# A change to a kernel

A Trainium2 kernel in raw Bass. Each change is traced through the code before it is run; then its result is given, and at the end why.

## The inputs

From the reference program:

~~~python
kernel_name = 'mk_lm_tower_d1_tok_ids512_r4_189e75'
~~~

The reference program's inputs, by name, type and shape:

~~~text
x: int32 [128, 128]
L0_tok_weight: float32 [12500, 128]
L0_tok_num_value: int32 [12500]
L0_tok_is_num: bool [12500]
L0_attn_Wq: float32 [128, 512]
L0_attn_Wkv: float32 [128, 1024]
L0_attn_scale: float32 [8]
L0_attn_mix_pre: float32 [8, 8]
L0_attn_mix_post: float32 [8, 8]
L0_attn_Wout: float32 [512, 128]
L0_attn_bout: float32 [128]
L0_ffn_Wr_sp: float32 [128, 8]
L0_ffn_br_sp: float32 [8]
L0_ffn_Wr_fq: float32 [128, 8]
L0_ffn_br_fq: float32 [8]
L0_ffn_Ws1: float32 [128, 512]
L0_ffn_bs1: float32 [512]
L0_ffn_Ws2: float32 [512, 128]
L0_ffn_bs2: float32 [128]
L0_ffn_W1_sp: float32 [8, 128, 512]
L0_ffn_b1_sp: float32 [8, 512]
L0_ffn_W2_sp: float32 [8, 512, 128]
L0_ffn_b2_sp: float32 [8, 128]
L0_ffn_W1_fq: float32 [8, 128, 512]
L0_ffn_b1_fq: float32 [8, 512]
L0_ffn_W2_fq: float32 [8, 512, 128]
L0_ffn_b2_fq: float32 [8, 128]
~~~

## The kernel

This version passes the check below. Parts that the changes do not touch are left out, as marked.

~~~python
from contextlib import ExitStack
import concourse.bass as bass
from concourse import mybir
F32 = mybir.dt.float32
F32R = mybir.dt.float32r
BF16 = mybir.dt.bfloat16
I32 = mybir.dt.int32
U8 = mybir.dt.uint8
ALU = mybir.AluOpType
ACT = mybir.ActivationFunctionType
X_AXIS = mybir.AxisListType.X
P = 128
VOCAB, D = 12500, 128
B, N = 128, 128
TILES = B * N // P
H, DH = 8, 64
HD = H * DH
HC = HD // P
# ... lines 19 to 21 left out
ROWS = E * CAP
BANKS = 2
RE = BANKS * E
EPS = 1e-5
# ... lines 26 to 30 left out
PI_BELOW = 3.1415925
HEAD = 8
ZERO_ROWS = 10
FILLS = ROWS // P // ZERO_ROWS
DROPPED = 1 << 20
# ... lines 36 to 41 stand in the diff
RING = EACH
BATCH = 8
LATE = TILES - 2 * BATCH
VR = VOCAB // P
REST = VOCAB - VR * P
VS = VR + 1
VC = 8
CHUNKS = -(-VS // VC)
def need(eng, sem, count, most=None):
    if isinstance(count, int):
        if most is not None:
            count = min(count, most)
        if count <= 0:
            return
    eng.wait_ge(sem, count)
def need_apart(eng, sem, count):
    need(eng, sem, count)
    if not isinstance(count, int):
        eng.nop(nofuse=True)
class Chain:
    def __init__(self, eng, sem):
        self.eng, self.sem, self.n, self.at = eng, sem, 0, None
    def inc(self, ins):
        self.n += 1
        ins.then_inc(self.sem, 1)
    def wait(self, apart=False):
        if self.at is None:
            self.eng.wait_ge(self.sem, self.n)
        else:
            i, first, per, before = self.at
            self.eng.wait_ge(self.sem, i * per + (self.n - first * per))
            if apart:
                self.eng.nop(nofuse=True)
    def __call__(self, ins):
        self.inc(ins)
        self.wait()
    def enter(self, i, first, per):
        self.at = (i, first, per, self.n)
    def leave(self, rounds):
        _, _, per, before = self.at
        assert self.n - before == per, (self.n - before, per)
        self.n = before + per * rounds
        self.at = None
def pipelined(eng, step, body, first, last, lead, end, chain=None, per=0):
# ... lines 86 to 100 left out
def build(nc, x, weight, num_value, is_num, Wq, Wkv, scale, mix_pre, mix_post, Wout, bout,
# ... lines 102 to 104 left out
    sent = [nc.dram_tensor(f"sent_{b}", (ROWS, WIDE), F32).ap() for b in ("sp", "fq")]
    turned = nc.dram_tensor("turned", (TILES // 4, P, 4 * P), F32).ap()
    answers = [nc.dram_tensor(f"answers_{b}", (B * N, D), F32).ap() for b in ("sp", "fq")]
    with ExitStack() as whole:
        def keep(name, shape, dt=F32):
            return whole.enter_context(nc.sbuf_tensor(name, shape, dt))
        ident = keep("ident", [P, P])
        h_sb = keep("h_sb", [P, TILES * D])
        ids = keep("ids", [P, B], I32)
        gates = keep("gates", [P, TILES * BANKS])
        x2 = keep("x2", [P, 16, WIDE])
        to_row = [keep(f"to_row{k}", [P, BATCH * BANKS], I32) for k in range(2)]
# ... lines 117 to 122 stand in the diff
        with ExitStack() as s:
            zeros = s.enter_context(nc.sbuf_tensor("zeros", [P, ZERO_ROWS, WIDE], F32))
            s_zeroed = s.enter_context(nc.semaphore("s_zeroed"))
            C = RouterConstants(lambda n, shape, dt=F32: s.enter_context(nc.sbuf_tensor(n, shape, dt)))
            mats = {n: s.enter_context(nc.sbuf_tensor(n, [P, H * D], F32R))
                    for n in ("M_hi", "M_lo", "N_hi", "N_lo")}
            masked = [s.enter_context(nc.sbuf_tensor(f"masked{k}", [P, H * N], F32)) for k in range(2)]
            off_diag = s.enter_context(nc.sbuf_tensor("off_diag", [P, N], I32))
# ... lines 131 to 142 stand in the diff
        self.power, self.var = sb("power", [P, 8]), sb("var", [P, 8])
        self.wr, self.br_b, self.bout_b = sb("wr", [P, RE]), sb("br_b", [P, RE]), sb("bout_b", [P, D])
        self.tri = sb("tri", [P, P], BF16)
        self.ones = sb("ones", [P, P], BF16)
        self.rank, self.rank_i = sb("rank", [P, E]), sb("rank_i", [P, E], I32)
        self.chosen = sb("chosen", [P, (BATCH + 1) * RE], BF16)
        self.carry = sb("carry", [P, RE])
        self.mv1 = [sb(f"mv1_{k}", [P, 4, 2]) for k in range(2)]
# ... lines 151 to 157 left out
def load_expert(sp, weights, e, slot, sem):
# ... lines 159 to 166 left out
    for dst, one in zip((slot.w1[:, :], slot.b1_c[:, :], slot.w2[:, :, :], slot.b2_b[:, :]), src):
        sp.dma_start(dst, one, allow_slow_non_contiguous=True).then_inc(sem, 16)
def split_expert(nc, dve, slot, s_hi, s_lo, count):
    nc.vector.tensor_copy(slot.w1_hi[:, :], slot.w1[:, :]).then_inc(s_hi, 1)
    dve.wait_ge(s_hi, count)
    nc.vector.tensor_tensor(slot.w1_lo[:, :], slot.w1[:, :], slot.w1_hi[:, :].bitcast(F32), ALU.subtract).then_inc(s_lo, 1)
def setup(nc, x, weight, num_value, is_num, Wq, Wkv, scale, mix_pre, mix_post, Wout,
# ... lines 174 to 180 left out
    with ExitStack() as s:
        def sb(name, shape, dt=F32):
            return s.enter_context(nc.sbuf_tensor(name, shape, dt))
        def pb(name, width):
            return s.enter_context(nc.psum_tensor(name, [P, width], F32))
        def sem(name):
            return s.enter_context(nc.semaphore(name))
# ... lines 188 to 220 left out
        S = {n: sem("s_" + n) for n in names}
# ... lines 222 to 228 left out
        def _(pool):
# ... lines 230 to 238 left out
            rows = freq_i[:, :].rearrange("q (r d) -> q r d", r=VC)
# ... lines 240 to 291 left out
        def _(sp):
# ... lines 293 to 323 left out
        def _(act):
# ... lines 325 to 335 left out
            def remix(c):
                for g in range(H):
                    ins = nc.scalar.activation(mixed[:, HC + c, g * D:(g + 1) * D], mix_src[:, HC + c, :], ACT.Copy,
# ... lines 339 to 377 left out
        def _(pe):
# ... lines 379 to 384 left out
            def angles(c):
# ... lines 386 to 389 left out
                for at in range(0, n * D, 512):
                    w = min(512, n * D - at)
                    ins = nc.tensor.matmul(ps_a[c % 2][:, at:at + w], numT[:, c * P:(c + 1) * P], freq[:, at:at + w],
                                           start=True, stop=True)
                ins.then_inc(S["angle"], 1)
            def turn(k):
# ... lines 396 to 400 left out
                for c in range(HC):
                    src = wq[:, c * P:(c + 1) * P] if k == 0 else wkv[:, (k - 1) * HD + c * P:(k - 1) * HD + (c + 1) * P]
                    ins = nc.tensor.transpose(ps_t[:, c * P:(c + 1) * P], src, ident[:, :])
# ... lines 404 to 415 left out
            def product(w, c, half):
# ... lines 417 to 424 left out
                ins = nc.tensor.matmul(dst, (wkT, wvT)[w][:, c, :], mixed[:, w * HC + c, half * 512:(half + 1) * 512],
# ... lines 426 to 428 left out
            for c in range(4):
                ins = number_rows(c)
# ... lines 431 to 433 left out
            for c in range(4, CHUNKS):
                ins = number_rows(c)
# ... lines 436 to 447 left out
        def _(dve):
# ... lines 449 to 467 left out
            for part_of, whole in ((slice(0, CHUNKS - 1), slice(0, VC)), (slice(CHUNKS - 1, CHUNKS), slice(0, last))):
                n = VC if part_of.start == 0 else last
                src = num_f[:, part_of.start * VC:part_of.start * VC + (part_of.stop - part_of.start) * n].rearrange("p (c r) -> p c r", r=n)
                nc.vector.tensor_tensor(num_hl[:, part_of, whole, 1], src, num_hl[:, part_of, whole, 0].bitcast(F32),
                                        ALU.subtract).then_inc(S["num_f"], 1)
            link.inc(nc.vector.tensor_copy(mask[:, 0:VR], isn[:, 0:VR]))
            link.inc(nc.vector.tensor_copy(mask[:, VR:VS], rest_isn[:, 0:1]))
            link.wait()
            dve.wait_ge(S["weights"], 16 * 7)
            nc.vector.tensor_copy(idx_f[:, :], idx_i[:, :]).then_inc(S["coef"], 1)
            nc.vector.tensor_scalar(mixes[:, 0, :], pre[:, :], sc[:, 0:1], None, ALU.mult).then_inc(S["coef"], 1)
            def reduce(c):
                w = rows_of(c) * D
                a, t, out = ps_a[c % 2][:, 0:w], turns[c % 2][:, 0:w], angle[c % 3][:, 0:w]
                dve.wait_ge(S["whole"], c + 1)
                link(nc.vector.scalar_tensor_tensor(a, t, -TWO_PI_HI, a, ALU.mult, ALU.add))
                nc.vector.scalar_tensor_tensor(out, t, -TWO_PI_LO, a, ALU.mult, ALU.add).then_inc(S["reduced"], 1)
# ... lines 485 to 505 left out
            for half, src in enumerate((ps_t, ps_c)):
                at = slice(half * 512, (half + 1) * 512)
                dve.wait_ge(S["hi"], 2 + half)
                link.inc(nc.vector.tensor_tensor(mats["N_lo"][:, at], src[:, :], mats["N_hi"][:, at].bitcast(F32), ALU.subtract))
            link.wait()
def send(nc, sent, x2, to_row, t, b, sem):
    c = (t % BATCH) * BANKS + b
    nc.gpsimd.indirect_dma_start(
# ... lines 514 to 520 stand in the diff
    with ExitStack() as s:
        def sb(name, shape, dt=F32):
            return s.enter_context(nc.sbuf_tensor(name, shape, dt))
        def pb(name, cols):
            return s.enter_context(nc.psum_tensor(name, [P, cols], F32))
        def sem(name):
            return s.enter_context(nc.semaphore(name))
        chosen, carry, rank, mv1, mv2, var = C.chosen, C.carry, C.rank, C.mv1, C.mv2, C.var
        got_all = sb("got", [P, 8, D])
        got = [got_all[:, k, :] for k in range(8)]
        gi = [sb(f"gi{k}", [P, 4], I32) for k in range(2)]
        x1 = [sb(f"x1_{k}", [P, 2 * D]) for k in range(2)]
        xT_hi = sb("xT_hi", [P, 4, 2 * N], F32R)
        xT_lo = sb("xT_lo", [P, 4, 2 * N], F32R)
        w_hi = [sb(f"w_hi{k}", [P, 2, H, N], F32R) for k in range(2)]
        w_lo = [sb(f"w_lo{k}", [P, 2, H, N], F32R) for k in range(2)]
# ... lines 537 to 545 left out
        rstd = [sb(f"rstd{k}", [P, 8]) for k in range(2)]
# ... lines 547 to 556 left out
        over = sb("over", [P, BATCH * BANKS])
        ps_s = pb("ps_s", H * N)
        ps_ut = pb("ps_ut", H * D)
        ps_w = [pb(f"ps_w{k}", 512) for k in range(2)]
        ps_x = pb("ps_x", 512)
# ... lines 562 to 571 stand in the diff
        s_got = [sem(f"a_got{k}") for k in range(8)]
        s_sent = [sem(f"a_sent{k}") for k in range(8)]
        s_kept = [sem(f"a_kept{k}") for k in range(2)]
        block = s.enter_context(nc.Block(no_gpsimd_drain=True))
        def live(i, k):
            return not isinstance(i, int) or 0 <= BODY * i + k < TILES
        def tile(i, k):
# ... lines 579 to 586 stand in the diff
            return i * (BODY // 4) + k // 4
        def batch(i, k):
            return i * (BODY // BATCH) + k // BATCH
        def landed(i, k):
            return (i * (BODY // 8) + k // 8 + 1) * 16
        @block.sync
        def _(sp):
            load_expert(sp, bank, 0, first, first.loaded)
            W1, b1, W2, _ = shared
            sp.dma_start(bs1_c[:, :], b1.rearrange("(c p) -> p c", p=P), allow_slow_non_contiguous=True).then_inc(S["head_w"], 16)
            for b in range(BANKS):
                z_t = sent[b].rearrange("(p n r) d -> n p (r d)", p=P, r=ZERO_ROWS)
                for n in range(FILLS):
                    sp.wait_ge(S["scored"], b * FILLS + n + 1)
                    sp.dma_start(z_t[n], zeros[:, :, :].rearrange("p r d -> p (r d)")).then_inc(s_zeroed, 16)
            def clear(n):
                a_t = answers[n // CLEARS].rearrange("(p n r) d -> n p r d", p=P, r=CLEAR_ROWS)
                sp.dma_start(a_t[n % CLEARS], zeros[:, 0:CLEAR_ROWS, 0:D]).then_inc(s_cleared, 16)
            for q in range(QUADS):
                sp.wait_ge(S["x2T"], q + 1)
                sp.dma_start(turned[q], x2T[q % 2][:, :]).then_inc(s_kept[q % 2], 16)
                clear(q)
                if q == QUADS - 3:
                    sp.wait_ge(S["x_made"], GROUPS)
                    sp.wait_ge(S["resid"], TILES)
                    sp.dma_start(ws1, W1.rearrange("p (f c) -> p f c", f=FC)).then_inc(S["head_w"], 16)
# ... lines 613 to 618 stand in the diff
            def step(i, k):
                j = k % 4
                if live(i, k - 2):
                    need(pool, S["rtot"], tile(i, k - 1))
                    need(pool, S["turned"], tile(i, k - 3))
                    nc.gpsimd.tensor_tensor(prob[k % 2][:, :].rearrange("p (g j) -> p g j", g=H),
                                            expd[k % 2][:, :].rearrange("p (g j) -> p g j", g=H),
                                            rtotal[k % 2][:, :].unsqueeze(2).to_broadcast([P, H, N]),
                                            ALU.mult).then_inc(S["normed"], 1)
                if live(i, k + 10):
                    if (k + 10) % 4 == 0:
                        q = quad(i, k + 10)
                        if (not isinstance(i, int)) or q >= 2:
                            for b in range(4):
                                pool.wait_ge(s_got[(k + 10 + b) % 8], landed(i, k + 2 + b))
                        link(nc.gpsimd.tensor_copy(gi[((k + 10) // 4) % 2][:, :], ids[:, bass.ds(tile(i, k + 10), 4)]))
                    need(pool, S["x_made"], group(i, k + 2) + 1)
                    need_apart(pool, S["resid"], tile(i, k + 3))
                    nc.gpsimd.indirect_dma_start(
# ... lines 638 to 650 stand in the diff
                    need(pool, S["x2"], group(i, k - 12), GROUPS)
                    if not isinstance(i, int):
                        pool.nop(nofuse=True)
                    m1, m2 = mv1[(k // 4 + 1) % 2], mv2[(k // 4) % 2]
                    link.inc(nc.gpsimd.tensor_scalar(var[:, 0:4], m1[:, :, 1], 1.0, EPS, ALU.mult, ALU.add))
                    link(nc.gpsimd.tensor_scalar(var[:, 4:8], m2[:, :, 1], 1.0, EPS, ALU.mult, ALU.add))
                    nc.gpsimd.tensor_tensor(rstd[(k // 4) % 2][:, :], var[:, :], C.power[:, :], ALU.pow).then_inc(S["rstd"], 1)
                if live(i, k - 20):
                    t = k - 20
                    if isinstance(i, int) and t == 0:
                        pool.wait_ge(s_zeroed, 16 * BANKS * FILLS)
# ... lines 662 to 666 left out
            for k in range(8):
                pool.wait_ge(s_sent[k], TILES // 16 * 64 - 32)
        @block.tensor
        def _(pe):
            def step(i, k):
# ... lines 672 to 674 left out
                    need(pe, S["h1"], tile(i, k - 4), TILES)
# ... lines 676 to 681 left out
                    need(pe, S["h1"], tile(i, k - 4), TILES)
# ... lines 683 to 700 left out
                if live(i, k - 3):
# ... lines 702 to 705 left out
                    mm.then_inc(S["turned"], 1)
                if k % 2 and live(i, k + 3):
# ... lines 708 to 713 left out
                    mm.then_inc(S["x_turned"], 1)
                if live(i, 2 * (k // 2 + 1)):
                    m = k // 2 + 1
                    need(pe, S["xlo"], group(i, 2 * m) + 1)
                    for q in (2 * (k % 2), 2 * (k % 2) + 1):
# ... lines 719 to 725 left out
                        mm.then_inc(S["w_made"], 1)
                if live(i, k - 4):
                    need(pe, S["turn_out"], tile(i, k - 3))
                    need(pe, S["u_out"], tile(i, k - 3))
                    need(pe, S["h1"], tile(i, k - 4))
# ... lines 731 to 737 left out
                    mm.then_inc(S["pv"], 1)
                if live(i, k - 3):
# ... lines 740 to 743 left out
                    for n, (lhs, rhs) in enumerate(((hi, "N_hi"), (hi, "N_lo"), (lo, "N_hi"))):
                        for half in range(2):
                            mm = nc.tensor.matmul(ps_ut[:, half * 512:(half + 1) * 512], lhs,
                                                  mats[rhs][:, half * 512:(half + 1) * 512], start=(n == 0), stop=(n == 2))
                    mm.then_inc(S["u_made"], 1)
                if j == 2 and live(i, k - 10):
                    need(pe, S["x2"], group(i, k - 10) + 2)
                    need(pe, S["xlo"], group(i, k + 2) + 1, GROUPS)
# ... lines 752 to 758 stand in the diff
                        need(pe, S["u_out"], TILES)
                        for b in range(2):
                            c = (n % 2) * 512 + b * P
                            mm = nc.tensor.transpose(ps_ut[:, c:c + P], x1[n % 2][:, b * D:(b + 1) * D], ident[:, :])
                        mm.then_inc(S["head_turned"], 1)
                    if 0 <= n - 1 < HEAD:
                        m = n - 1
                        pe.wait_ge(S["head_xlo"], m + 1)
                        pe.wait_ge(S["copied"], TILES)
# ... lines 768 to 774 left out
                    if 0 <= n - 2 < HEAD:
                        m = n - 2
                        pe.wait_ge(S["head_gelu"], m + 1)
                        need(pe, S["head_out"], m - 1)
                        for b in range(2):
                            for f in range(FC):
# ... lines 781 to 786 stand in the diff
            def step(i, k):
                j = k % 4
                def exps(heads):
                    for g in heads:
                        ins = nc.scalar.activation(expd[(k - 1) % 2][:, g * N:(g + 1) * N],
                                                   masked[(k - 1) % 2][:, g * N:(g + 1) * N], ACT.Exp,
# ... lines 793 to 797 left out
                    need(act, S["pv"], tile(i, k - 5))
# ... lines 799 to 810 left out
                    need(act, S["turned"], tile(i, k - 2))
                    need(act, S["pv"], tile(i, k - 4))
                    nc.scalar.activation(probT[(k - 3) % 2][:, :], ps_ut[:, :], ACT.Copy).then_inc(S["turn_out"], 1)
                if live(i, 2 * (k // 2 + 1)):
                    m = k // 2 + 1
                    for q in (2 * (k % 2), 2 * (k % 2) + 1):
                        need(act, S["w_made"], group(i, 2 * m) * 4 + q + 1)
                        need(act, S["scored"], tile(i, 2 * m) - 2)
                        nc.scalar.activation(w_hi[m % 2][:, :, 2 * q:2 * q + 2, :].rearrange("p b g j -> p g b j"),
                                             ps_w[q % 2][:, :].rearrange("p (g b j) -> p g b j", g=2, b=2),
                                             ACT.Copy).then_inc(S["w_hi"], 1)
                if k % 2 and live(i, k + 3):
                    m = group(i, k + 3)
                    need(act, S["x_turned"], m + 1)
                    need(act, S["u_made"], tile(i, k + 3) - 6)
                    nc.scalar.activation(xT_hi[:, ((k + 3) // 2) % 4, :], ps_x[:, 0:2 * N], ACT.Copy).then_inc(S["xhi"], 1)
                if live(i, k - 1):
                    exps(range(3, 8)).then_inc(S["expd"], 1)
# ... lines 829 to 835 stand in the diff
                        nc.scalar.activation(xT_hi[:, n % 4, :], ps_ut[:, (n % 2) * 512:(n % 2) * 512 + GROUP],
                                             ACT.Copy).then_inc(S["head_xhi"], 1)
                    if 0 <= n - 1 < HEAD:
                        m = n - 1
                        act.wait_ge(S["head_up"], m + 1)
                        act.wait_ge(S["normed"], TILES)
                        need(act, S["head_down"], m - 1)
                        for f in range(FC):
                            ins = nc.scalar.activation(hidden(expd[m % 2], f), hidden(ps_s, f), ACT.Gelu, bias=bs1_c[:, f:f + 1])
                        ins.then_inc(S["head_gelu"], 1)
            pipelined(act, step, BODY, FIRST, LAST, LEAD, END)
        @block.vector
        def _(dve):
            link = Chain(dve, S["chain"])
            def by_expert(t):
# ... lines 851 to 856 stand in the diff
                    need(dve, S["expd"], tile(i, k - 1))
                    need(dve, S["normed"], tile(i, k - 3))
                    nc.vector.reciprocal(rtotal[k % 2][:, :], total[(k - 2) % 4][:, :]).then_inc(S["rtot"], 1)
                if j == 0 and live(i, k - 12):
                    c = (k - 12) % BATCH * RE
                    need(dve, S["logit"], quad(i, k - 12) + 1)
                    nc.vector.tensor_tensor(logits[:, c:c + 4 * RE].rearrange("p (t e) -> p t e", t=4),
                                            ps_o[:, LOGIT_COL + c:LOGIT_COL + c + 4 * RE].rearrange("p (t e) -> p t e", t=4),
                                            C.br_b[:, :].unsqueeze(1).to_broadcast([P, 4, RE]), ALU.add).then_inc(S["logit_out"], 1)
                if k % BATCH == 2 and live(i, k - 18):
                    need(dve, S["cum"], batch(i, k - 18) + 1)
                    nc.vector.tensor_tensor(counts[:, :].rearrange("p (t e) -> p t e", e=RE),
                                            ps_o[:, CUM_COL:CUM_COL + (BATCH + 1) * RE].rearrange("p (t e) -> p t e", e=RE),
                                            carry[:, :].unsqueeze(1).to_broadcast([P, BATCH + 1, RE]), ALU.add).then_inc(S["cum_out"], 1)
# ... lines 871 to 883 left out
                if live(i, 2 * (k // 2 + 1)):
                    m = k // 2 + 1
                    for q in (2 * (k % 2), 2 * (k % 2) + 1):
                        need(dve, S["w_hi"], group(i, 2 * m) * 4 + q + 1)
                        dst, hi = (w[m % 2][:, :, 2 * q:2 * q + 2, :].rearrange("p b g j -> p g b j") for w in (w_lo, w_hi))
                        nc.vector.tensor_tensor(dst, ps_w[q % 2][:, :].rearrange("p (g b j) -> p g b j", g=2, b=2),
                                                hi.bitcast(F32), ALU.subtract).then_inc(S["w_lo"], 1)
                next(route, None)
# ... lines 892 to 898 stand in the diff
                        a = ((t // 4) % 2, t % 4)
                        mean, rs = mv2[a[0]][:, a[1], 0:1], rstd[a[0]][:, 4 + a[1]:5 + a[1]]
                        ins = nc.vector.tensor_scalar(x2[:, t % 16, 0:D], h_sb[:, bass.ds(tile(i, t) * D, D)], mean, rs,
                                                      ALU.subtract, ALU.mult)
                    ins.then_inc(S["x2"], 1)
                    if j == 2:
                        q0 = (k - 10) % 16
                        link.inc(nc.vector.tensor_copy(x2[:, q0:q0 + 4, D], C.token[:, bass.ds(tile(i, k - 10), 4)]))
                        n2 = norm2[:, bass.ds(tile(i, k - 10) * 2, 8)].rearrange("p (t c) -> p t c", c=2)
# ... lines 908 to 923 stand in the diff
                if live(i, k - 4):
                    hk = h_sb[:, bass.ds(tile(i, k - 4) * D, D)]
                    need(dve, S["pv"], tile(i, k - 3))
                    need(dve, S["resid"], tile(i, k - 3))
                    nc.vector.tensor_tensor(hk, ps_o[:, 0:D], hk, ALU.add).then_inc(S["h1"], 1)
# ... lines 929 to 938 stand in the diff
                if k % 2 and live(i, k + 3):
                    need(dve, S["xhi"], group(i, k + 3) + 1)
                    c = ((k + 3) // 2) % 4
                    nc.vector.tensor_tensor(xT_lo[:, c, :], ps_x[:, 0:2 * N], xT_hi[:, c, :].bitcast(F32), ALU.subtract).then_inc(S["xlo"], 1)
                if live(i, k - 4):
                    link.wait(apart=True)
                    ins = nc.vector.bn_aggr(mv2[((k - 4) // 4) % 2][:, k % 4, :], stat[4 + j][:, :])
                    if j == 3:
                        ins.then_inc(S["stat2"], 1)
# ... lines 948 to 951 left out
                def head_norm(n):
                    need(dve, S["head_turned"], n - 1)
                    for b in range(2):
                        t = 2 * n + b
                        ins = nc.vector.tensor_scalar(x1[n % 2][:, b * D:(b + 1) * D], h_sb[:, t * D:(t + 1) * D],
                                                      norm2[:, 2 * t:2 * t + 1], norm2[:, 2 * t + 1:2 * t + 2],
                                                      ALU.subtract, ALU.mult)
                    ins.then_inc(S["head_made"], 1)
# ... lines 960 to 966 stand in the diff
                        nc.vector.tensor_copy(ws1_hi, ws1).then_inc(S["head_hi"], 1)
                        head_norm(0)
                        dve.wait_ge(S["head_hi"], 1)
                        link.inc(nc.vector.tensor_tensor(ws1_lo, ws1, ws1_hi.bitcast(F32), ALU.subtract))
                    if n + 1 < HEAD:
                        head_norm(n + 1)
                    if n < HEAD:
                        dve.wait_ge(S["head_xhi"], n + 1)
                        nc.vector.tensor_tensor(xT_lo[:, n % 4, :], ps_ut[:, (n % 2) * 512:(n % 2) * 512 + GROUP],
                                                xT_hi[:, n % 4, :].bitcast(F32), ALU.subtract).then_inc(S["head_xlo"], 1)
                    if 0 <= n - 2 < HEAD:
# ... lines 978 to 980 left out
                        nc.vector.tensor_tensor(h, ps_w[m % 2][:, 0:GROUP], h, ALU.add).then_inc(S["head_out"], 1)
            def router(i, k):
                at = k % BATCH
                if not live(i, k - 16 - at):
                    return
                if at == 0:
# ... lines 987 to 989 left out
                    link.wait()
                    link.inc(nc.vector.tensor_tensor(by_expert(work2), by_expert(logits), over_experts(top), ALU.is_equal))
                    nc.vector.tensor_tensor(by_expert(work), by_expert(logits), over_experts(top), ALU.subtract).then_inc(S["gate_in"], 1)
                    yield
                    link.wait()
                    link.inc(nc.vector.tensor_tensor(by_expert(work2), by_expert(work2),
                                                     rank[:, :].unsqueeze(1).to_broadcast([P, BATCH * BANKS, E]), ALU.mult))
                if at == 1:
                    link.wait()
                    link.inc(nc.vector.tensor_reduce(key[:, :], by_expert(work2), X_AXIS, ALU.max))
                    yield
                    link.wait()
                    nc.vector.tensor_tensor(by_expert(chosen)[:, 0:BATCH * BANKS, :], rank[:, :].unsqueeze(1).to_broadcast([P, BATCH * BANKS, E]),
                                            over_experts(key), ALU.is_equal).then_inc(S["chosen"], 1)
                if at == 2:
# ... lines 1005 to 1008 left out
                    link.wait()
# ... lines 1010 to 1014 left out
                if at == 3:
                    link.wait()
# ... lines 1017 to 1019 left out
                    link.wait()
                    link.inc(nc.vector.scalar_tensor_tensor(slot[:, :], place[:, :], float(CAP), key[:, :], ALU.min, ALU.add))
                    c = tile(i, k - 19) * BANKS
                    link.inc(nc.vector.scalar_tensor_tensor(gates[:, bass.ds(c, BATCH * BANKS)], place[:, :], CAP + 0.5, gate[:, :],
                                                            ALU.is_lt, ALU.mult))
                    yield
                    link.wait()
# ... lines 1027 to 1033 stand in the diff
    BODY = 2 * EACH
    PAIRS = ALL // BODY
# ... lines 1036 to 1049 stand in the diff
        ps_x = [s.enter_context(nc.psum_tensor(f"ex_ps_x{k}", [P, 512], F32)) for k in range(2)]
        ps_h = [s.enter_context(nc.psum_tensor(f"ex_ps_h{k}", [P, FC, G], F32)) for k in range(2)]
        ps_o = [s.enter_context(nc.psum_tensor(f"ex_ps_o{k}", [P, 512], F32)) for k in range(2)]
        S = {n: sem(n) for n in ("turned", "xhi", "xlo", "up", "gelu", "down", "out", "late")}
# ... lines 1054 to 1060 stand in the diff
        def group(i, k):
            return i * BODY + k
        def expert(i, k):
            return i * 2 + k // EACH
        def side(k):
# ... lines 1066 to 1078 left out
        def _(sp):
            bs2 = banks[BANKS][3]
            sp.dma_start(bs2_b[:, :], bs2.rearrange("(o d) -> o d", o=1).to_broadcast([P, D])).then_inc(s_bs2, 16)
            def step(i, k, bank):
                a = k + 4
                if opening(i, a):
                    need(sp, S["w_lo"], expert(i, a) - 1)
                    need_apart(sp, S["down"], group(i, a) - EACH)
# ... lines 1087 to 1093 stand in the diff
                        sp.wait_ge(S["late"], 16 * LATES)
                    src = sent[b][bass.ds((group(i, a) - b * GROUPS) * G, G), :]
                    sp.dma_start(rows[a % RING][:, :, :], src.rearrange("(s p) d -> p s d", p=P)).then_inc(s_in[a % RING], 16)
            looped(sp, step)
            for a in range(BACK):
                at = slice(a % 2 * G, (a % 2 + 1) * G)
                sp.dma_start(xT[a][:, :], turned[(HEAD + a) // 2, :, at]).then_inc(s_x[a], 16)
        @block.tensor
        def _(pe):
            def step(i, k, bank):
                if live(i, k + 1):
                    c, r = (k + 1) % 2, (k + 1) % RING
                    pe.wait_ge(s_in[r], (ring(i, k + 1) + 1) * 16)
# ... lines 1107 to 1109 left out
                    mm.then_inc(S["turned"], 1)
# ... lines 1111 to 1132 left out
        def _(act):
            def step(i, k, bank):
                if live(i, k + 1):
# ... lines 1136 to 1138 left out
                    nc.scalar.activation(xT_hi[c][:, :], ps_x[c][:, 0:G], ACT.Copy).then_inc(S["xhi"], 1)
                if live(i, k):
# ... lines 1141 to 1143 left out
                    for f in range(FC):
                        ins = nc.scalar.activation(hid[c][:, f, :], ps_h[c][:, f, :], ACT.Gelu, bias=slot[side(k)].b1_c[:, f:f + 1])
# ... lines 1146 to 1148 left out
        def _(dve):
# ... lines 1150 to 1160 left out
                    nc.vector.tensor_tensor(xT_lo[c][:, :], ps_x[c][:, 0:G], xT_hi[c][:, :].bitcast(F32), ALU.subtract).then_inc(S["xlo"], 1)
# ... lines 1162 to 1173 left out
        def _(pool):
# ... lines 1175 to 1186 left out
def shared_ffn(nc, first, answers, turned, h_sb, gates, xT, s_x, res, s_scattered, out):
    G = GROUP
    GROUPS = B * N // G - HEAD
    BODY, FIRST, LAST = 4, GROUPS // 4, GROUPS // 4
    ALL = BANKS * EACH * E
    with ExitStack() as s:
        def sb(n, shape, dt=F32):
            return s.enter_context(nc.sbuf_tensor(f"sh_{n}", shape, dt))
        def sem(n):
            return s.enter_context(nc.semaphore(f"sh_{n}"))
# ... lines 1197 to 1203 left out
        ps_h = [s.enter_context(nc.psum_tensor(f"sh_ps_h{k}", [P, FC, G], F32)) for k in range(2)]
        ps_o = [s.enter_context(nc.psum_tensor(f"sh_ps_o{k}", [P, 512], F32)) for k in range(2)]
        S = {n: sem(n) for n in ("xhi", "xlo", "up", "gelu", "down", "half", "part", "out",
                                 "one_back", "one_part", "one_out", "one_put")}
# ... lines 1208 to 1210 left out
        def live(i, k):
            return not isinstance(i, int) or 0 <= BODY * i + k < GROUPS
        def group(i, k):
            return i * BODY + k
        def tile(i, k, b):
            return (group(i, k) + HEAD) * 2 + b
# ... lines 1217 to 1225 left out
        def _(sp):
            def load_x(i, a):
                need(sp, S["xlo"], group(i, a) - BACK + 1)
                q = (i * BODY + HEAD + a) // 2 if isinstance(i, int) else i * (BODY // 2) + (HEAD + a) // 2
                at = slice(a % 2 * G, (a % 2 + 1) * G)
# ... lines 1231 to 1260 left out
        def _(pe):
# ... lines 1262 to 1284 left out
        def _(act):
            def step(i, k):
# ... lines 1287 to 1291 left out
                if live(i, k):
# ... lines 1293 to 1295 left out
                    for f in range(FC):
                        ins = nc.scalar.activation(hid[c][:, f, :], ps_h[c][:, f, :], ACT.Gelu, bias=first.b1_c[:, f:f + 1])
# ... lines 1298 to 1300 left out
        def _(dve):
            def step(i, k):
# ... lines 1303 to 1305 left out
                    nc.vector.tensor_tensor(xT_lo[c][:, :], xT[(k + 1) % BACK][:, :], xT_hi[c][:, :].bitcast(F32), ALU.subtract).then_inc(S["xlo"], 1)
                if live(i, k - 1):
# ... lines 1308 to 1310 left out
                    for b in range(2):
                        t = tile(i, k - 1, b)
                        ins = nc.vector.scalar_tensor_tensor(part[c][:, b, :], back[0][r][:, b, :], gates[:, bass.ds(t * 2, 1)],
# ... lines 1314 to 1316 left out
                    for b in range(2):
                        t = tile(i, k - 1, b)
                        ins = nc.vector.scalar_tensor_tensor(part[c][:, b, :], back[1][r][:, b, :], gates[:, bass.ds(t * 2 + 1, 1)],
# ... lines 1320 to 1356 left out
~~~

## The check

Each version is built for the chip and then run in the instruction-level simulator with its race detector on. The run must end, and the outputs must be finite and agree with the reference within bounds. A version can fail by a data race, a semaphore race, a deadlock, NaN or inf, wrong values, a read of memory that it has not written, or a refusal by the build. The simulator fills memory that was never written with NaN and refuses most reads of bytes that still belong to an earlier tile.

## Change 1, to the kernel above

~~~diff
--- before.py
+++ after.py
@@ -36,6 +36,8 @@
 WIDE = D + 4
 CLEAR_ROWS = 8
 BACK = 4
+AHEAD = 2
+WARM = 24
 CLEARS = B * N // P // CLEAR_ROWS
 GROUP = 2 * P
 EACH = CAP // GROUP
@@ -117,6 +119,8 @@
         norm2 = keep("norm2", [P, TILES * 2])
         s_scattered = [whole.enter_context(nc.semaphore(f"scattered{k}")) for k in range(RING)]
         s_cleared = whole.enter_context(nc.semaphore("s_cleared"))
+        rows = [keep(f"rows{k}", [P, 2, WIDE]) for k in range(RING)]
+        s_in = [whole.enter_context(nc.semaphore(f"rows_in{k}")) for k in range(RING)]
         banks = ((W1_sp, b1_sp, W2_sp, b2_sp), (W1_fq, b1_fq, W2_fq, b2_fq), (Ws1, bs1, Ws2, bs2))
         first = ExpertSlot(keep, 0)
         first.loaded, first.s_hi, first.s_lo = (whole.enter_context(nc.semaphore(n)) for n in ("w_loaded", "w_hi", "w_lo"))
@@ -131,12 +135,12 @@
             setup(nc, x, weight, num_value, is_num, Wq, Wkv, scale, mix_pre, mix_post, Wout,
                   bout, Wr_sp, br_sp, Wr_fq, br_fq, table, sent, ident, ids, mats, masked, off_diag, h_sb, zeros, C, x2)
             attention(nc, banks[0], banks[2], first, C, table, sent, ident, h_sb, ids,
-                      gates, norm2, x2, to_row, mats, masked, off_diag, zeros, s_zeroed, answers, s_cleared, turned)
+                      gates, norm2, x2, to_row, mats, masked, off_diag, zeros, s_zeroed, answers, s_cleared, turned, rows, s_in)
         res = [keep(f"res{k}", [P, 2, D]) for k in range(RING)]
         tokens = [keep(f"tokens{k}", [P, 2], I32) for k in range(RING)]
         xT = [keep(f"xT{k}", [P, GROUP]) for k in range(BACK)]
         s_x = [whole.enter_context(nc.semaphore(f"xT_in{k}")) for k in range(BACK)]
-        experts(nc, banks, first, sent, x2, to_row, answers, ident, h_sb, res, tokens, turned, xT, s_x, s_scattered, s_cleared)
+        experts(nc, banks, first, sent, x2, to_row, answers, ident, h_sb, res, tokens, rows, s_in, turned, xT, s_x, s_scattered, s_cleared)
         shared_ffn(nc, first, answers, turned, h_sb, gates, xT, s_x, res, s_scattered, out.rearrange("b n d -> (b n) d"))
 class RouterConstants:
     def __init__(self, sb):
@@ -514,7 +518,7 @@
         sent[b], bass.IndirectOffsetOnAxis(ap=to_row[(t // BATCH) % 2][:, c:c + 1], axis=0),
         x2[:, t % 16, :], None, bounds_check=ROWS - 1, oob_is_err=False).then_inc(sem, 16)
 def attention(nc, bank, shared, first, C, table, sent, ident, h_sb, ids, gates, norm2,
-              x2, to_row, mats, masked, off_diag, zeros, s_zeroed, answers, s_cleared, turned):
+              x2, to_row, mats, masked, off_diag, zeros, s_zeroed, answers, s_cleared, turned, rows, s_in):
     BODY, FIRST, LAST, LEAD, END = 16, 8, 8, 12, TILES + 20
     GROUPS, QUADS = TILES // 2, TILES // 4
     LOGIT_COL, CUM_COL = D, D + BATCH * RE
@@ -562,10 +566,11 @@
         ps_o = pb("ps_o", 512)
         ws1, ws2, bs1_c = got_all[:, 0:FC, :], got_all[:, FC:2 * FC, :], sb("bs1_c", [P, FC])
         ws1_hi, ws1_lo = w_hi[0][:, 0, 0:FC, :], w_lo[0][:, 0, 0:FC, :]
-        AFTER = {132: (0,), 133: (1,), 134: (2,), 135: (3,), 136: (4,), 139: range(5, HEAD + 2)}
+        AFTER = {132: (0,), 133: (1,), 135: (2,), 136: (3,), 138: (4,), 139: range(5, HEAD + 2)}
+        BEHIND = {132: (0,), 133: (1,), 135: (2,), 137: (3,), 139: range(4, HEAD + 2)}
         names = ("head_w", "head_hi", "head_made", "head_turned", "head_xhi", "head_xlo", "head_up", "head_gelu",
                  "head_down", "head_out", "scored", "copied", "maxed", "expd", "rtot", "normed", "turned", "turn_out", "u_made", "u_out",
-                 "pv", "h1", "w_made", "w_hi", "w_lo", "x_made", "x_turned", "xhi", "xlo", "stat1", "stat2",
+                 "pv", "h1", "w_made", "w_hi", "w_lo", "x_made", "x_turned", "xhi", "xlo", "first_stat", "first_rstd", "stat1", "stat2",
                  "rstd", "x2", "x2_turned", "x2T", "logit", "logit_out", "chosen", "cum", "cum_out", "routed",
                  "gate_in", "gate_exp", "resid", "chain", "pchain")
         S = {n: sem("a_" + n) for n in names}
@@ -579,8 +584,8 @@
             return i * BODY + k
         def group(i, k):
             return i * (BODY // 2) + k // 2
-        def head_stages(i, k):
-            return AFTER.get(k, ()) if isinstance(i, int) else ()
+        def head_stages(k, at=None):
+            return (AFTER if at is None else at).get(k, ())
         def hidden(t, f):
             return t[:, f * GROUP:(f + 1) * GROUP]
         def quad(i, k):
@@ -613,6 +618,10 @@
                     sp.dma_start(ws2, W2.rearrange("(c p) d -> p c d", p=P)).then_inc(S["head_w"], 16)
             for k in range(2):
                 sp.wait_ge(s_kept[k], 16 * QUADS // 2)
+            for k in range(8):
+                sp.wait_ge(s_sent[k], TILES // 16 * 64 - 32)
+            for a in range(AHEAD):
+                sp.dma_start(rows[a][:, :, :], sent[0][a * GROUP:(a + 1) * GROUP, :].rearrange("(s p) d -> p s d", p=P)).then_inc(s_in[a], 16)
         @block.gpsimd
         def _(pool):
             link = Chain(pool, S["pchain"])
@@ -638,13 +647,19 @@
                         got[(k + 10) % 8][:, :], None, table,
                         bass.IndirectOffsetOnAxis(ap=gi[((k + 10) // 4) % 2][:, (k + 10) % 4:(k + 10) % 4 + 1], axis=0),
                     ).then_inc(s_got[(k + 10) % 8], 16)
-                if live(i, k + 7):
-                    pool.wait_ge(s_got[(k + 7) % 8], landed(i, k + 7))
-                    nc.gpsimd.tensor_tensor(h_sb[:, bass.ds(tile(i, k + 7) * D, D)], got[(k + 7) % 8][:, :],
+                for t in range(5) if k == -3 else (k + 7,) if k > -3 and live(i, k + 7) else ():
+                    pool.wait_ge(s_got[t % 8], landed(i, t))
+                    nc.gpsimd.tensor_tensor(h_sb[:, t * D:(t + 1) * D], got[t % 8][:, :],
                                             C.bout_b[:, :], ALU.add).then_inc(S["resid"], 1)
-                if j == 0 and (live(i, k + 4) or live(i, k - 8)):
+                if k in (-6, -5):
+                    c = slice(2 * k + 12, 2 * k + 14)
+                    need(pool, S["first_stat"], k + 7)
+                    link.wait()
+                    link(nc.gpsimd.tensor_scalar(var[:, c], mv1[0][:, c, 1], 1.0, EPS, ALU.mult, ALU.add))
+                    nc.gpsimd.tensor_tensor(rstd[1][:, c], var[:, c], C.power[:, c], ALU.pow).then_inc(S["first_rstd"], 1)
+                if j == 0 and k >= 0 and (live(i, k + 4) or live(i, k - 8)):
                     if live(i, k + 4):
-                        need(pool, S["stat1"], quad(i, k + 4) + 1)
+                        need(pool, S["stat1"], quad(i, k) + 1)
                     if live(i, k - 8):
                         need(pool, S["stat2"], quad(i, k - 8) + 1)
                     need(pool, S["x_made"], group(i, k), GROUPS)
@@ -752,7 +767,7 @@
                     for b in range(4):
                         mm = nc.tensor.transpose(ps_x[:, b * N:(b + 1) * N], x2[:, (k - 10 + b) % 16, 0:D], ident[:, :])
                     mm.then_inc(S["x2_turned"], 1)
-                for n in head_stages(i, k):
+                for n in head_stages(k):
                     if n < HEAD:
                         pe.wait_ge(S["head_made"], n + 1)
                         need(pe, S["head_xlo"], n - 1)
@@ -781,6 +796,8 @@
                                 mm = nc.tensor.matmul(ps_w[m % 2][:, b * D:(b + 1) * D], hidden(expd[m % 2], f)[:, b * P:(b + 1) * P],
                                                       ws2[:, f, :], start=(f == 0), stop=(f == FC - 1))
                         mm.then_inc(S["head_down"], 1)
+            for _ in range(WARM):
+                nc.tensor.matmul(ps_o[:, 0:D], ident[:, :], ident[:, :], start=True, stop=True)
             pipelined(pe, step, BODY, FIRST, LAST, LEAD, END)
         @block.scalar
         def _(act):
@@ -829,7 +846,7 @@
                 if k % BATCH == 1 and live(i, k - 17):
                     need(act, S["gate_in"], batch(i, k - 17) + 1)
                     nc.scalar.activation(expo[:, :], work[:, :], ACT.Exp).then_inc(S["gate_exp"], 1)
-                for n in head_stages(i, k):
+                for n in head_stages(k, BEHIND):
                     if n < HEAD:
                         act.wait_ge(S["head_turned"], n + 1)
                         need(act, S["head_up"], n - 3)
@@ -851,6 +868,14 @@
                 return t[:, :].rearrange("p (n e) -> p n e", e=E)
             def over_experts(t):
                 return t[:, :].unsqueeze(2).to_broadcast([P, BATCH * BANKS, E])
+            def normalize(t0):
+                need(dve, S["x_turned"], t0 // 2 - 1)
+                for b in range(2):
+                    t = t0 + b
+                    mean, rs = mv1[(t // 4) % 2][:, t % 4, 0:1], rstd[(t // 4 - 1) % 2][:, t % 4:t % 4 + 1]
+                    ins = nc.vector.tensor_scalar(x1[(t0 // 2) % 2][:, b * D:(b + 1) * D], got[t % 8][:, :], mean, rs,
+                                                  ALU.subtract, ALU.mult)
+                ins.then_inc(S["x_made"], 1)
             def step(i, k):
                 j = k % 4
                 if live(i, k - 2):
@@ -892,7 +917,7 @@
                 if j in (1, 2) and live(i, k - 8 - (j == 1)):
                     t0 = k - 8 - (j == 1)
                     if j == 1:
-                        need(dve, S["rstd"], quad(i, k) + 2)
+                        need(dve, S["rstd"], quad(i, k) + 1)
                     need(dve, s_sent[t0 // 2 % 8], i * 64 + t0 // 16 * 64)
                     for b in range(2):
                         t = t0 + b
@@ -908,16 +933,9 @@
                         a = ((k - 10) // 4) % 2
                         link.inc(nc.vector.tensor_copy(n2[:, :, 0], mv2[a][:, :, 0]))
                         link.inc(nc.vector.tensor_copy(n2[:, :, 1], rstd[a][:, 4:8]))
-                if k % 2 == 0 and live(i, k + 4):
-                    need(dve, S["rstd"], quad(i, k) + 2)
-                    need(dve, S["x_turned"], group(i, k + 2))
-                    for b in range(2):
-                        t = k + 4 + b
-                        a = ((t // 4) % 2, t % 4)
-                        mean, rs = mv1[a[0]][:, a[1], 0:1], rstd[(t // 4 - 1) % 2][:, a[1]:a[1] + 1]
-                        ins = nc.vector.tensor_scalar(x1[((k + 4) // 2) % 2][:, b * D:(b + 1) * D], got[t % 8][:, :], mean, rs,
-                                                      ALU.subtract, ALU.mult)
-                    ins.then_inc(S["x_made"], 1)
+                if k % 2 == 0 and k >= 0 and live(i, k + 4):
+                    need(dve, S["rstd"], quad(i, k) + 1)
+                    normalize(k + 4)
                 if live(i, k + 8):
                     dve.wait_ge(s_got[k % 8], landed(i, k + 8))
                     link.inc(nc.vector.bn_stats(stat[j][:, :], got[k % 8][:, :]))
@@ -929,10 +947,15 @@
                 if live(i, k + 8):
                     link.wait(apart=True)
                     ins = nc.vector.bn_aggr(mv1[((k + 8) // 4) % 2][:, k % 4, :], stat[j][:, :])
-                    if j == 3:
+                    if k in (-7, -5):
+                        ins.then_inc(S["first_stat"], 1)
+                    elif j == 3:
                         ins.then_inc(S["stat1"], 1)
                     else:
                         link.inc(ins)
+                    if k in (-6, -4):
+                        need(dve, S["first_rstd"], k // 2 + 4)
+                        normalize(k + 6)
                 if live(i, k - 4):
                     need_apart(dve, S["h1"], tile(i, k - 3))
                     link.inc(nc.vector.bn_stats(stat[4 + j][:, :], hk))
@@ -960,7 +983,7 @@
                 if isinstance(i, int) and k == TILES:
                     dve.wait_ge(first.loaded, 64)
                     split_expert(nc, dve, first, first.s_hi, first.s_lo, 1)
-                for n in head_stages(i, k):
+                for n in head_stages(k, BEHIND):
                     if n == 0:
                         dve.wait_ge(S["scored"], TILES)
                         dve.wait_ge(S["head_w"], 48)
@@ -1027,7 +1050,7 @@
                     nc.vector.tensor_tensor(to_row[((k - 19) // BATCH) % 2][:, :], slot[:, :], over[:, :], ALU.add).then_inc(S["routed"], 1)
             pipelined(dve, step, BODY, FIRST, LAST, LEAD, END, link, VCHAIN)
             link.wait()
-def experts(nc, banks, first, sent, x2, to_row, answers, ident, h_sb, res, tokens, turned, xT, s_x, s_scattered, s_cleared):
+def experts(nc, banks, first, sent, x2, to_row, answers, ident, h_sb, res, tokens, rows, s_in, turned, xT, s_x, s_scattered, s_cleared):
     G = GROUP
     GROUPS = EACH * E
     ALL = BANKS * GROUPS
@@ -1036,14 +1059,13 @@
     LOOPS = ((1, E // 2 - 1), (E // 2 + 1, PAIRS - 1))
     LOADS = 64
     LATES = TILES - LATE
-    LATE_AT = (*range(BODY), *range(3 * BODY, 3 * BODY + LATES - BODY))
+    LATE_AT = tuple(range(1, 1 + 2 * LATES, 2))
     with ExitStack() as s:
         def sb(n, shape, dt=F32):
             return s.enter_context(nc.sbuf_tensor(f"ex_{n}", shape, dt))
         def sem(n):
             return s.enter_context(nc.semaphore(f"ex_{n}"))
         slot = [first, ExpertSlot(sb, 1)]
-        rows = [sb(f"rows{k}", [P, 2, WIDE]) for k in range(RING)]
         xT_hi = [sb(f"xT_hi{k}", [P, G], F32R) for k in range(2)]
         xT_lo = [sb(f"xT_lo{k}", [P, G], F32R) for k in range(2)]
         hid = [sb(f"hid{k}", [P, FC, G]) for k in range(2)]
@@ -1054,7 +1076,6 @@
         S["w_hi"], S["w_lo"] = first.s_hi, first.s_lo
         bs2_b, s_bs2 = sb("bs2_b", [P, D]), sem("bs2")
         s_w = [first.loaded, sem("loaded")]
-        s_in = [sem(f"in{k}") for k in range(RING)]
         block = s.enter_context(nc.Block(no_gpsimd_drain=True))
         def live(i, k):
             return not isinstance(i, int) or 0 <= BODY * i + k < ALL
@@ -1087,7 +1108,7 @@
                     need_apart(sp, S["out"], group(i, a) - EACH)
                     b = bank_of(i, a, bank)
                     load_expert(sp, banks[b], expert(i, a) - b * E, slot[side(a)], s_w[side(a)])
-                if live(i, a):
+                if live(i, a) and a >= AHEAD:
                     b = bank_of(i, a, bank)
                     need(sp, S["xlo"], group(i, a) - RING + 1)
                     if isinstance(i, int) and group(i, a) == GROUPS:
~~~

### Trace

1. Hunks in order:
   - constants `AHEAD`, `WARM`
   - `rows`/`s_in` moved from experts to the whole kernel, and signatures
   - `AFTER` retimed, `BEHIND` added for ACT and DVE
   - semaphores `first_stat`, `first_rstd`
   - `head_stages` without `i`
   - SP waits `s_sent`, then loads `rows[0..1]` from `sent[0]`
   - GpSimd batches the first residual adds at k=-3, gives quad 0 an early rstd at k=-6,-5, and skips the rstd step for k<0
   - PE runs 24 warm matmuls into `ps_o`
   - DVE gets `normalize`, and rstd counts drop by one
   - experts: new `LATE_AT`, and loads only for `a >= AHEAD`

2. Is `h_sb[:, t * D:(t + 1) * D]` wrong without `tile(i, ...)`? FIRST and LAST are both 8, and 8*16 = 128 = TILES. The old head keys (132 to 139) and `k == TILES` require an int `i` with k counted over the whole range, so i=0. With i=0, `tile(0, k+7)` is k+7. `pipelined` itself is left out. At k=-3, tiles 0..4 are added; at k=-2, tile 5; then one per step. Each tile is added once, in order.

3. Gather reuse of `got`. Gather 8 at k=-2 writes got[0] and waits `x_made` >= 1 and `resid` >= 1. The residual of tile 0 is issued at k=-3 and `normalize(0)` at DVE k=-6. Gather 7 at k=-3 needs x_made 0 and resid 0, so it does not block. Gather 9 needs x_made 1 and resid 2, which are available. No cycle here.

4. Quad 0 statistics. DVE aggregates tile 0 at k=-8 (chain), tile 1 at k=-7 (`first_stat`=1), tile 2 at k=-6 (chain) and tile 3 at k=-5 (`first_stat`=2). GpSimd k=-6 uses columns 0:2 and needs 1; k=-5 uses columns 2:4 and needs 2. The tile 0 aggregate is covered because DVE's `link.wait(apart=True)` at k=-7 precedes the tile 1 aggregate; tile 2 is covered likewise at k=-5. `var` is written through `link(...)`, so the pow reads finished data.

5. DVE k=-6 waits `first_rstd` >= 1 and normalizes tiles 0,1; k=-4 waits 2 and normalizes 2,3. They read `rstd[(0-1)%2]` = rstd[1], the buffer GpSimd wrote, and mv1[0]. Tile 1's aggregate is not on the chain, but `first_stat` then `first_rstd` orders it. GpSimd k=-5 needs DVE k=-5, which needs only GpSimd k=-6. The waits go forward.

6. Shifted counts. `stat1` now starts with tile 7 (k=-1). GpSimd k=0 wants quad(0)+1 = 1, and k=120 wants 31, while quads 1..31 give 31. `rstd` starts at k=0. DVE k=0 wants 1, k=9 wants 3 (k=0,4,8), k=133 wants 34 (k=0..132 by 4 is 34). The k=0 write uses mv1[1] and rstd[0], which tiles 4..7 read. At k=4, rstd[1] is rewritten after `x_made` >= 2, so normalize(2) has finished. The `var` rewrite at k=0 follows `stat1`, raised after DVE waited `first_rstd` 2. `normalize(4)` waits x_turned 1, the old number.

7. Warm matmuls: fp32 `ident` from setup, 128 columns, start and stop set, in one bank. Later PE writes of `ps_o[:, 0:D]` follow in PE order, and the Trainium skill states matmuls complete in program order. The printed `ps_o` readers on DVE wait `pv`, `logit` or `cum`, raised by later PE work. No collision is shown.

8. Head stages. PE runs n=2 at 135, 3 at 136, 4 at 138; ACT and DVE run 2 at 135, 3 at 137, 4..9 at 139.
   - PE n=3 (136) needs head_made 4 and xlo 3 from DVE stage 2 (135), and gelu 2 from ACT stage 2.
   - ACT stage 3 (137) needs head_turned 4 and head_up 3, both from PE 136.
   - PE n=4 (138) needs head_made 5 and xlo 4 from DVE 137, and gelu 3 from ACT 137.
   - DVE at 138 needs `cum` 16; PE raises it at 138 before its head wait, and waits there only for DVE steps up to 137, so it can be raised.
   - At 139, DVE and ACT stage 4 need PE's stage 4, from 138.

   No cycle appears.

9. Preload. Each `s_sent[k]` collects seven full rounds of 64 plus 32 in the last, where the second bank is late: 480. SP waits 8*64-32 = 480, the full total, so all bank 0 rows have landed; the Trainium skill says only the full increment shows that. Could rows 0 and 1 be loaded twice? In experts a = k+4, so a=0,1 occur only for negative k in the opening, now skipped. PE's wait on `s_in[r]` still sees the first 16 on each ring slot. The rows tiles now sit outside the attention scratch, so no aliasing.

10. `LATE_AT`. It has LATES = 16 entries: 1,3,...,31. `ps_o` needs 128+17*RE <= 512, so E <= 11. The old list, split at BODY with a tail from 3*BODY, fits E=8 and EACH=5 (BODY=10, GROUPS=40). SP wants `late` at k=36 of the unrolled count, and 31 comes before that. Yet LOOPS is then ((1,3),(5,7)): entries 11..29 fall in pairs 1 and 2. If those were traced with a register `i` and the sends keyed on int `i`, ten sends would vanish and SP would hang. Both `looped` and the GpSimd user of `LATE_AT` are left out, so the printed lines do not settle it. Count and deadline agree with the wait.

11. Space: rows adds EACH*1056 bytes during setup and attention, about 5 KiB if EACH=5. The full total cannot be formed from the printed lines.

12. Weighing: the early statistics, counts, head order and preload all close. The riskiest new access is SP's read of `sent[0]`, closed by `sp.wait_ge(s_sent[k], TILES // 16 * 64 - 32)`. The remaining risk is `LATE_AT` crossing the looped pairs, which would show as a hang. The forecast is a pass, with moderate confidence.

Verdict before the run: it passes the check (chance of passing: 62 in 100).

### Result

The version passed the check. It also gave the right result on a Trainium2 chip.

## Why change 1 passed

A near version deadlocked:

~~~text
DeadlockException: Deadlock detected!
simulate(): machine quiescent with 8 timeline(s) still parked — deadlock:
  Core 0: DVE waits for PL, PL waits for DVE.
  Core 0: DVE is stuck at I-14539 (TensorScalarPtr, kernel.py:926): a_rstd (Sem175) is 3 and must be >= 4. PL I-1011 (TensorTensor, kernel.py:672) would add 1, but comes 24 instructions after I-970, where PL is stuck; 30 more instructions would add to it.
  Core 0: PL is stuck at I-970 (EventSemaphore, just before kernel.py:633): a_rtot (Sem156) is 8 and must be >= 9. DVE I-14556 (Reciprocal, kernel.py:884) would add 1, but comes 10 instructions after I-14539, where DVE is stuck; 119 more instructions would add to it.
[cut]
~~~

From that version to this one:

~~~diff
--- before.py
+++ after.py
@@ -918,5 +918,5 @@
                     t0 = k - 8 - (j == 1)
                     if j == 1:
-                        need(dve, S["rstd"], quad(i, k) + 2)
+                        need(dve, S["rstd"], quad(i, k) + 1)
                     need(dve, s_sent[t0 // 2 % 8], i * 64 + t0 // 16 * 64)
                     for b in range(2):
~~~

The break that the near version shows is in the renumbered `rstd` count. Quad 0's first reciprocal deviations now raise `first_rstd`, and the GpSimd step carries `k >= 0`, so `rstd` rises at k=0, 4, 8, ...: three by k=8, the fourth at k=12. At k=9 DVE builds `x2` for tiles 0 and 1 from `rstd[0][:, 4:]`, which GpSimd writes at k=8. `quad(i, k) + 1` gives 3, exactly that write. GpSimd k=8 can run: its `stat1` 3, `stat2` 1, `x_made` 6 (4 for the `rstd` write, 6 for the gather) and `rtot` 7 come from DVE steps no later than 8.

The near version kept `+ 2`, so DVE at k=9 asked for 4. Its message fits: DVE is stuck with a_rstd 3 needing 4; GpSimd is stuck with a_rtot 8 needing 9, the wait `tile(i, k - 1)` of step 10. The ninth `rtot` is DVE's reciprocal of step 10, behind the stuck instruction; the fourth `rstd` is GpSimd's step 12, behind its own. In the kernel before the change `+ 2` was right, because a GpSimd step at k=-4 raised `rstd` once more.

The rule, from the code and the message: a count must follow its increments, and an in-order engine cannot reach one queued behind its own wait.

The trace in hindsight. The forecast was right. Step 6 decided it for DVE: "k=9 wants 3 (k=0,4,8)", with the last demand, 34 at k=133, met by 34 increments. It did not name the cycle an excess count closes (DVE k=9, GpSimd k=10, DVE k=10), and step 12 put the greatest risk elsewhere. Step 2 leaned on `pipelined`, which is left out, and step 10 assumed E=8 and EACH=5 and could not see `looped`; the pass settles that no hang arises there. Step 11 could form no space total; the build accepted it. The chip run also gave the right result.

To carry over. When the first rounds of a signalled step move to another semaphore, recount every wait on the old one, and for each check that the increment it names comes before any step of the producer that needs the waiting engine to go on.
